# A change to a kernel

A Trainium2 kernel in raw Bass. Each change is traced through the code before it is run; then its result is given, and at the end why.

## The inputs

From the reference program:

~~~python
kernel_name = 'mk_lm_tower_d2_tok_ids768_r4_0ce7c9'
~~~

The reference program's inputs, by name, type and shape:

~~~text
x: int32 [4, 1024]
L0_tok_weight: float32 [192, 50257]
L0_attn_W_qkv: float32 [12, 16, 48]
L0_attn_b_qkv: float32 [12, 48]
L0_attn_W_out: float32 [192, 192]
L0_attn_b_out: float32 [192]
L0_ffn_router_w: float32 [192, 8]
L0_ffn_router_b: float32 [8]
L0_ffn_w1: float32 [8, 192, 512]
L0_ffn_w2: float32 [8, 192, 512]
L0_ffn_w3: float32 [8, 512, 192]
L1_attn_w_qkv: float32 [576, 192]
L1_attn_b_qkv: float32 [576]
L1_attn_w_proj: float32 [192, 192]
L1_attn_b_proj: float32 [192]
L1_attn_projection: float32 [64, 16]
L1_ffn_w_router: float32 [8, 192]
L1_ffn_expert_bias: float32 [8]
L1_ffn_Wg: float32 [8, 384, 192]
L1_ffn_Wu: float32 [8, 384, 192]
L1_ffn_Wd: float32 [8, 192, 384]
L1_ffn_sg: float32 [384, 192]
L1_ffn_su: float32 [384, 192]
L1_ffn_sd: float32 [192, 384]
~~~

## The kernel

This version passes the check below. Parts that the changes do not touch are left out, as marked.

~~~python
from contextlib import ExitStack, contextmanager
import numpy as np
import concourse.bass as bass
from concourse import mybir
F32 = mybir.dt.float32
BF16 = mybir.dt.bfloat16
I32 = mybir.dt.int32
U32 = mybir.dt.uint32
ALU = mybir.AluOpType
ACT = mybir.ActivationFunctionType
AX = mybir.AxisListType
P = 128
D = 192
DB = D - P
B, S = 4, 1024
T = B * S
NT = T // P
CT = 4
CHUNK = CT * P
TB = S // P
H, HD = 12, 16
GH = 4
NG = H // GH
GD = GH * HD
E = 8
EPS = 1e-5
SCALE0 = float(D) ** -0.5
PARTS = 3
Q_STACK = (0, 0, 1, 1, 0, 2)
K_STACK = (0, 1, 0, 1, 2, 0)
SK = len(Q_STACK) * HD
# ... lines 32 to 36 left out
START = 1
@contextmanager
def semaphores(nc):
    taken = []
    def new_sem(name, start=START):
        taken.append(nc.alloc_semaphore(name))
        if start:
            nc.sync.sem_inc(taken[-1], start)
        return taken[-1]
    yield new_sem
# ... lines 47 to 55 left out
def sems(new_sem, names):
    return {n: new_sem(n) for n in names.split()}
# ... lines 58 to 60 left out
        last = nc.vector.bn_stats(stats[:, j, :], tile)
# ... lines 62 to 64 left out
        last = nc.vector.bn_aggr(mv[:, j, :], stats[:, j, :])
# ... lines 66 to 74 left out
        last = nc.vector.tensor_scalar(normed[:, j, :], tile, mv[:, j, 0:1], tmp[:, j:j + 1],
                                       ALU.subtract, ALU.mult)
# ... lines 77 to 85 left out
def load_stacks(eng, s, b, g):
    for which, (stack, order) in enumerate(((s.q_stack, Q_STACK), (s.k_stack, K_STACK))):
        for k, part in enumerate(order):
            src = s.qk_parts[which, part, bass.ds(b * D + g * GD, GD), :]
            eng.dma_start(stack[k * HD:(k + 1) * HD, g, :, :],
                          src.rearrange("(s r) t -> r s t", r=HD)).then_inc(s.loaded[g], 16)
def embed_and_project(nc, a, s):
    with ExitStack() as ctx:
        new_sem = ctx.enter_context(semaphores(nc))
        def sb(name, shape, dt=F32):
            return ctx.enter_context(nc.sbuf_tensor("ep_" + name, shape, dt))
        h, v_nat, ps = s.h, s.v_nat, s.psum
# ... lines 98 to 114 left out
        m = sems(new_sem, "ep_ids ep_weights ep_ones ep_ident ep_qk_ps ep_v_left ep_link ep_pool_link ep_rest")
        two = {n: [new_sem(f"ep_{n}{u}") for u in range(2)] for n in
               ("var", "std", "xn", "xt_ps", "xt", "v_ps", "high", "middle", "low", "sent")}
        gathered = [new_sem(f"ep_gathered{t}", start=0) for t in range(TB)]
# ... lines 119 to 122 left out
        def _(pool):
# ... lines 124 to 129 left out
            for chunk in range(-GATHERED_AHEAD, NT // CT):
                for t in range((chunk + GATHERED_AHEAD) * CT, min((chunk + GATHERED_AHEAD + 1) * CT, NT)):
                    if t >= TB:
                        pool.wait_ge(gathered[t % TB], 16 * (t // TB))
                    pool.indirect_dma_start(out=h[:, t, :], out_offset=None, in_=a["table"],
                                            in_offset=bass.IndirectOffsetOnAxis(ap=ids[:, t:t + 1], axis=0)
                                            ).then_inc(gathered[t % TB], 16)
# ... lines 137 to 160 left out
        def _(dve):
            nc.vector.memset(xt_b[DB:DB + 1, :, :], 1.0).then_inc(m["ep_ones"], 1)
            def tiles_of(u, k):
                return [h[:, k * TB + (u * CT + j), :] for j in range(CT)]
# ... lines 165 to 175 left out
            def split(u, k, r):
# ... lines 177 to 186 left out
            def step(this, prev, nxt):
# ... lines 188 to 191 left out
                split(u, k, 0)
                if nxt:
                    normalise(*nxt, link)
                for half in range(2):
                    dve.wait_ge(two["v_ps"][u], START + 2 * k + half + 1)
                    nc.vector.tensor_copy(v_nat[:, bass.ds(k * TB + u * CT + 2 * half, 2), :],
                                          ps[:, PS_V + half, 0:2 * D].rearrange("p (t d) -> p t d", d=D)
                                          ).then_inc(m["ep_v_left"], 1)
                split(u, k, 1)
                split(u, k, 2)
# ... lines 202 to 207 left out
                act.wait_ge(two["var"][u], START + k + 1)
                nc.scalar.activation(std[:, u], var_eps[:, u], ACT.Sqrt).then_inc(two["std"][u], 1)
            def copy_xt(u, k):
                act.wait_ge(two["xt_ps"][u], START + k + 1)
                act.wait_ge(two["v_ps"][u], START + 2 * k)
                nc.scalar.copy(xt_a[:, u, :], ps[:, PS_XA, :]).then_inc(two["xt"][u], 1)
                nc.scalar.copy(xt_b[0:DB, u, :], ps[0:DB, PS_XB, :]).then_inc(two["xt"][u], 1)
            def start():
                root(0, 0)
                copy_xt(0, 0)
            def step(this, prev, nxt):
                u, k = this
                for r in range(3):
                    act.wait_ge(m["ep_qk_ps"], START + 3 * (2 * k + u) + r + 1)
                    act.wait_ge(two["middle"][u], START + 3 * k)
                    act.wait_ge(two["sent"][u], START + 64 * k)
                    nc.scalar.activation(full[:, u, r, :], ps[:, PS_QK + r, :], ACT.Identity, bias=bias[:, r:r + 1])
                    nc.scalar.activation(parts[:, u, r, 0, :], ps[:, PS_QK + r, :], ACT.Identity,
                                         bias=bias[:, r:r + 1]).then_inc(two["high"][u], 1)
                    if nxt and r == 0:
                        root(*nxt)
                if nxt:
                    copy_xt(*nxt)
            def finish():
                for u in range(2):
                    act.wait_ge(two["sent"][u], START + 64)
                load_stacks(act, s, 0, 0)
            pipeline(act, B, start, step, finish)
        @block.tensor
        def _(pe):
            pe.wait_ge(m["ep_ident"], START + 1)
            pe.wait_ge(m["ep_weights"], START + 80)
            pe.wait_ge(m["ep_ones"], START + 1)
            def transpose(u, k, prev):
                pe.wait_ge(two["xn"][u], START + k + 1)
                if prev:
                    pe.wait_ge(two["xt"][prev[0]], START + 2 * (prev[1] + 1))
                for j in range(CT):
                    nc.tensor.transpose(ps[:, PS_XA, j * P:(j + 1) * P], xn[:, u, j, 0:P], s.ident[:])
                    last = nc.tensor.transpose(ps[0:DB, PS_XB, j * P:(j + 1) * P], xn[:, u, j, P:D], s.ident[:])
                last.then_inc(two["xt_ps"][u], 1)
            def step(this, prev, nxt):
                u, k = this
                pe.wait_ge(two["xt"][u], START + 2 * (k + 1))
                for r in range(3):
                    if prev:
                        pe.wait_ge(two["high"][prev[0]], START + 3 * prev[1] + r + 1)
                    if r < 2:
                        last = nc.tensor.matmul(ps[:, PS_QK + r, :], w_a[:, r, :], xt_a[:, u, :], start=True, stop=True)
                    else:
                        last = nc.tensor.matmul(ps[:, PS_QK + r, :], w_b[:], xt_b[0:DB, u, :], start=True, stop=True)
                    last.then_inc(m["ep_qk_ps"], 1)
                for half in range(2):
                    pe.wait_ge(m["ep_v_left"], START + 2 * (2 * k + u))
                    for j in range(2):
                        toks = slice((2 * half + j) * P, (2 * half + j + 1) * P)
                        dst = ps[:, PS_V + half, j * D:(j + 1) * D]
                        nc.tensor.matmul(dst, xt_a[:, u, toks], wv_a[:], start=True, stop=False)
                        last = nc.tensor.matmul(dst, xt_b[:, u, toks], wv_b[:], start=False, stop=True)
                    last.then_inc(two["v_ps"][u], 1)
                if nxt:
                    transpose(*nxt, this)
            pipeline(pe, B, lambda: transpose(0, 0, None), step, lambda: None)
def softmax_attention(nc, s):
    with ExitStack() as ctx:
        new_sem = ctx.enter_context(semaphores(nc))
        def sb(name, shape, dt=F32):
# ... lines 275 to 298 stand in the diff
        zeros = sb("zeros", [P, D])
        zeroed, zeros_stored = (new_sem("sa_" + n) for n in ("zeroed", "zeros_stored"))
        inv_done, v_init, ones_row = (new_sem("sa_" + n)
                                      for n in ("inv_done", "v_init", "ones_row"))
        LOADS = 2 * len(Q_STACK)
# ... lines 304 to 311 stand in the diff
        def step_units(g, st, last):
            n1, n2 = g + 1, g + 2
            split, tail = [], []
            if st < STEPS - AHEAD:
                if not (last and n1 >= NG):
                    split = max_units(n1 % NG, (AHEAD + st) * PER, (AHEAD + st + 1) * PER)
            elif not (last and n2 >= NG):
                k = st - (STEPS - AHEAD)
                split = max_units(n2 % NG, k * PER, (k + 1) * PER)
            if st == 1 and g > 0:
                tail.append(("out", g - 1, 1))
            if st == TB + 1:
                tail.append(("out", g, 0))
            if st == STEPS - AHEAD + 1 and not (last and n1 >= NG):
                tail += [("rows", n1 % NG, 0), ("rows", n1 % NG, 1)]
            if st == STEPS - 1 and g == NG - 1:
                tail.append(("out", g, 1))
            return split, tail
        def order(last):
            return [u for g in range(NG) for st in range(STEPS) for part in step_units(g, st, last) for u in part]
        RING0 = len(before)
        RING = len(order(False))
        assert RING % SLOTS == 0
        place = {last: {u: n for n, u in enumerate(order(last))} for last in (False, True)}
        def turns(eng, body):
            with eng.Fori(0, B - 1) as b:
                body(b, False)
# ... lines 339 to 349 stand in the diff
                load_stacks(sp, s, 0, g)
            for n in (UNITS, UNITS + 1):
                sp.wait_ge(ring_free[n % SLOTS], START + n // SLOTS + 1)
            load_max(sp, 0, 0)
            sp.wait_ge(zeroed, START + 1)
            for x_rows, n in zip(s.x_rows, (blocks_of(1), blocks_of(2))):
                sp.dma_start(x_rows[0:n * P, :].rearrange("(n p) d -> p n d", p=P),
                             zeros[:].unsqueeze(1).to_broadcast([P, n, D])).then_inc(zeros_stored, 16)
            def sequence(b, last):
                for g in range(NG):
                    if not (last and g == NG - 1):
                        n1, b1 = ((g + 1) % NG, b + (g + 1) // NG)
                        for half in range(2):
                            r, k = uses(b, place[last][("rows", n1, half)])
                            sp.wait_ge(ring_free[r], START + k + 1)
# ... lines 365 to 371 stand in the diff
        @block.gpsimd
        def _(pool):
            nc.gpsimd.memset(v_ext[:], 0.0).then_inc(v_init, 1)
            pool.wait_ge(v_init, START + 1)
            nc.gpsimd.memset(v_ext[:, :, :, :, HD:HD + 1], 1.0).then_inc(v_init, 1)
            pool.wait_ge(v_init, START + 2)
            nc.gpsimd.memset(kst[SK:SK + 1, :, :, :], 1.0).then_inc(ones_row, 1)
            pool.wait_ge(ones_row, START + 1)
            with pool.Fori(0, B) as b:
                for g in range(NG):
                    pool.wait_ge(pv_done[g], START + STEPS * b)
                    src = v_nat[:, bass.ds(b * TB, TB), g * GD:(g + 1) * GD]
                    nc.gpsimd.tensor_copy(v_ext[:, g, :, :, 0:HD], src.rearrange("p t (s d) -> p t s d", s=GH)
                                          ).then_inc(v_ready[g], 1)
        @block.vector
# ... lines 387 to 397 stand in the diff
                                            ALU.mult).then_inc(ring_free[r], 1)
                else:
                    half = unit[2]
                    heads = slot.rearrange("p (i s w) -> p i s w", s=GH, w=W)
                    nc.vector.reciprocal(inv[:, half], heads[:, :, :, HD]).then_inc(inv_done, 1)
                    dve.wait_ge(inv_done, START + b * 2 * NG + 2 * g + half + 1)
                    dst = attn[:, bass.ds(b * TB + half * IT, IT), g * GD:(g + 1) * GD]
                    nc.vector.tensor_tensor(dst.rearrange("p i (s d) -> p i s d", s=GH), heads[:, :, :, 0:HD],
                                            inv[:, half].unsqueeze(3).to_broadcast([P, IT, GH, HD]),
                                            ALU.mult).then_inc(ring_free[r], 1)
            def combine(g, turn, n):
# ... lines 409 to 415 stand in the diff
                if unit[0] == "rows" and unit[2] == 0:
                    combine(unit[1], lambda i: (i % SLOTS, i // SLOTS), n - 1)
                consume(0, n, unit, n % SLOTS, n // SLOTS)
            def sequence(b, last):
                units = order(last)
                newest = {unit[1]: max(i for i, u in enumerate(units[:n]) if u[:2] == ("max", unit[1]))
                          for n, unit in enumerate(units) if unit[0] == "rows"}
                combine_at = {g: min(last_max + SLOTS, place[last][("rows", g, 0)]) for g, last_max in newest.items()}
                for n, unit in enumerate(units):
                    r, k = uses(b, n)
                    for g, last_max in newest.items():
                        if n == combine_at[g]:
                            combine(g, lambda i: uses(b, i), last_max)
                    if unit[0] == "rows":
                        dve.wait_ge(max_stored[unit[1]], START + 16 * (b + 1 if unit[1] == 0 else b))
                    consume(b, n, unit, r, k)
            turns(dve, sequence)
# ... lines 433 to 449 stand in the diff
                if k_half >= 2:
                    r, k = uses(b, place[last][("out", g - 1, half)])
                else:
                    r, k = uses(b - 1, place[False][("out", NG - 1, half)])
                act.wait_ge(ring_full[r], START + k + 1)
                nc.scalar.copy(out_t[:, half, :], ps[:, OUT, :]).then_inc(out_copied[half], 1)
            def sequence(b, last):
                for g in range(NG):
                    for st in range(STEPS):
                        exps(b, g, st)
                        if st == 0 and g > 0:
                            copy_out(b, g - 1, 1, last)
                        if st == TB:
                            copy_out(b, g, 0, last)
                copy_out(b, NG - 1, 1, last)
# ... lines 465 to 497 stand in the diff
                half, kt = st // TB, st % TB
                if st == 0:
# ... lines 500 to 506 stand in the diff
                last.then_inc(pv_done[g], 1)
            for n, unit in enumerate(before):
                if unit[0] == "max" and unit[2:] == (0, 0, 0):
                    pe.wait_ge(loaded[unit[1]], START + 16 * LOADS)
                if unit[0] == "rows":
# ... lines 512 to 533 stand in the diff
                                unit = left.pop(0)
                                ug = unit[1]
                                if unit[2:] == (0, 0, 0):
                                    pe.wait_ge(loaded[ug], START + 16 * LOADS * ((b if ug > g else b + 1) + 1))
                                produce(b, unit, *uses(b, n))
                                n += 1
                        for unit in tail:
                            if unit[0] == "rows":
                                pe.wait_ge(max_done[unit[1]], START + (b + 1 if unit[1] == 0 else b) + 1)
                            produce(b, unit, *uses(b, n))
                            n += 1
            turns(pe, sequence)
def close_attention(nc, a, s, layer):
    with ExitStack() as ctx:
        new_sem = ctx.enter_context(semaphores(nc))
        def sb(name, shape, dt=F32):
            return ctx.enter_context(nc.sbuf_tensor(f"ca{layer}_" + name, shape, dt))
        h, attn, ps = s.h, s.attn, s.psum
        router = a[f"w{layer}_router"]
        RB = router.shape[0] - P
        wo_a = sb("wo_a", [P, D])
        wo_b = sb("wo_b", [DB + 1, D])
        wr_a = sb("wr_a", [P, E])
        wr_b = sb("wr_b", [RB, E])
        rows = sb("rows", [P, 2, CT, D])
        rows_ta = sb("rows_ta", [P, 2, CHUNK])
        rows_tb = sb("rows_tb", [DB + 1, 2, CHUNK])
        x2 = sb("x2", [P, 2, CT, D])
        x2_ta = sb("x2_ta", [P, 2, CHUNK])
        x2_tb = sb("x2_tb", [DB + 1, 2, CHUNK])
        stats = sb("stats", [P, 2, CT, 6])
        mv = sb("mv", [P, 2, CT, 2])
        var_eps = sb("var_eps", [P, 2, CT])
        std = sb("std", [P, 2, CT])
        tmp = sb("tmp", [P, 2, CT])
        weights, ones, chain = (new_sem(f"ca{layer}_{n}") for n in ("weights", "ones", "chain"))
        two = {n: [new_sem(f"ca{layer}_{n}{u}") for u in range(2)] for n in
               ("rows", "rows_ps", "rows_act", "out_ps", "var", "std", "x2", "x2_ps", "x2_act", "x2_dve",
                "logits_ps", "logits", "kept", "added")}
        nc.all_engine_barrier()
        block = ctx.enter_context(nc.Block())
        PS_A, PS_B, PS_O, PS_XA, PS_XB, PS_L = 0, 1, 2, 4, 5, 6
        @block.sync
        def _(sp):
            for dst, src in ((wo_a[:], a[f"w{layer}_out"][0:P, :]), (wo_b[:], a[f"w{layer}_out"][P:D + 1, :]),
                             (wr_a[:], router[0:P, :]), (wr_b[:], router[P:, :])):
                sp.dma_start(dst, src).then_inc(weights, 16)
            for dst, src in s.expert_weights:
                sp.dma_start(dst, src).then_inc(s.experts_loaded, 16)
        def before(sem, u, k):
            return (sem[1], START + k) if u == 0 else (sem[0], START + k + 1)
        def tiles_of(chunk, first=0, n=CT):
            u, k = chunk
            return bass.ds(k * TB + (u * CT + first), n)
        @block.gpsimd
        def _(pool):
            def take(u, k):
                pool.wait_ge(two["rows_ps"][u], START + k)
                pool.nop(nofuse=True)
                nc.gpsimd.tensor_copy(rows[:, u], attn[:, tiles_of((u, k)), :]).then_inc(two["rows"][u], 1)
                pool.wait_ge(two["rows"][u], START + k + 1)
            def keep(u, k):
                pool.wait_ge(two["x2"][u], START + k + 1)
                pool.nop(nofuse=True)
                nc.gpsimd.tensor_copy(attn[:, tiles_of((u, k)), :], x2[:, u]).then_inc(two["kept"][u], 1)
            def step(this, prev, nxt):
                if nxt:
                    take(*nxt)
# ... lines 602 to 605 left out
        def _(dve):
# ... lines 607 to 617 left out
            def step(this, prev, nxt):
# ... lines 619 to 628 left out
                tiles = [h[:, k * TB + (u * CT + j), :] for j in range(CT)]
# ... lines 630 to 718 left out
def route(nc, a, s, layer, k_top):
    with ExitStack() as ctx:
        new_sem = ctx.enter_context(semaphores(nc))
        def sb(name, shape, dt=F32):
            return ctx.enter_context(nc.sbuf_tensor(f"ro{layer}_" + name, shape, dt))
        NBLK, KT = blocks_of(k_top), k_top * NT
        BEFORE = LEAD * layer
        ps = s.psum
# ... lines 727 to 737 left out
        scores = sb("scores", [P, NT, E])
# ... lines 739 to 755 left out
        m = {n: new_sem(f"ro{layer}_{n}") for n in
# ... lines 757 to 779 left out
        def _(act):
            act.wait_ge(m["shifted"], START + 1)
            nc.scalar.activation(exps[:], shifted[:], ACT.Exp).then_inc(m["exps"], 1)
        @block.vector
        def _(dve):
# ... lines 785 to 788 left out
            link(nc.vector.tensor_reduce(top[:], s.logits[:], AX.X, ALU.max))
# ... lines 790 to 792 left out
            link(nc.vector.tensor_reduce(total[:], exps[:], AX.X, ALU.add))
            link(nc.vector.reciprocal(total[:], total[:]))
            link(nc.vector.tensor_tensor(scores[:], exps[:], over(total[:].unsqueeze(2), te), ALU.mult))
            ranked = scores
            if layer == 1:
                dve.wait_ge(m["bias"], START + 16)
                link(nc.vector.tensor_tensor(choice[:], scores[:], over(bias[:].unsqueeze(1), te), ALU.add))
# ... lines 800 to 815 left out
            else:
                for k in range(k_top):
                    dve.wait_ge(m["chosen"], START + k + 1)
                    link(nc.vector.tensor_tensor(picked[:], scores[:], chosen[:, k], ALU.mult))
                    link(nc.vector.tensor_reduce(s.gate[:, k, :], picked[:], AX.X, ALU.add))
# ... lines 821 to 845 left out
            link(nc.vector.tensor_reduce(place_f[:], place[:], AX.X, ALU.add))
# ... lines 847 to 853 left out
            link(nc.vector.tensor_reduce(routed, reached[:], AX.X, ALU.add))
            link(nc.vector.tensor_scalar(routed, routed, float(E - 1), None, ALU.min))
            link(nc.vector.tensor_copy(s.owner[:, 0:NBLK + 2 * BEFORE], owner[:]))
def experts(nc, a, s, layer, k_top, x_rows, y_rows, out):
    with ExitStack() as ctx:
        new_sem = ctx.enter_context(semaphores(nc))
        def sb(name, shape, dt=F32):
            return ctx.enter_context(nc.sbuf_tensor(f"ex{layer}_" + name, shape, dt))
# ... lines 862 to 869 left out
        PAIRS = LAST + FIRST
        ps = s.psum
# ... lines 872 to 879 left out
        (loaded, x_ps, xt_done, half_done, gate_ps, silu_done, up_ps, g_done, g_ps, g_t_done, y_ps, y_done, stored,
         w_b_done, rows_placed) = (new_sem(f"ex{layer}_{n}") for n in (
             "loaded", "x_ps", "xt", "half", "gate_ps", "silu", "up_ps", "g", "g_ps", "g_t", "y_ps", "y", "stored",
             "w_b", "rows_placed"))
        scattered = [new_sem(f"ex{layer}_scattered{i}", start=0) for i in range(8)]
        if layer == 1:
            PAIR, BUFS = 2, 4
            ROUNDS = NT // (BUFS * PAIR)
            rows = sb("rows", [P, BUFS, k_top, PAIR, D])
            landed = [[new_sem(f"ex_landed{p}_{i}", start=0) for i in range(k_top * PAIR)] for p in range(BUFS)]
            weighted, out_stored = (new_sem("ex_" + n) for n in ("weighted", "out_stored"))
            summed = [new_sem(f"ex_summed{p}") for p in range(BUFS)]
# ... lines 892 to 931 left out
        def _(sp):
# ... lines 933 to 949 left out
            if layer == 1:
                for i in range(0, NT // PAIR, 2):
                    for p in (i % BUFS, (i + 1) % BUFS):
                        sp.wait_ge(summed[p], START + k_top * (i // BUFS + 1))
                    first, n = i * PAIR, 2 * PAIR
                    sp.dma_start(out[first * P:(first + n) * P, :].rearrange("(t p) d -> p t d", p=P),
                                 s.h[:, first:first + n, :]).then_inc(out_stored, 16)
# ... lines 957 to 978 left out
        def _(dve):
# ... lines 980 to 1004 left out
            def mix(n):
# ... lines 1006 to 1008 left out
                pair = slice(n * PAIR, (n + 1) * PAIR)
                for k in range(k_top):
                    weight = s.gate[:, k, pair].unsqueeze(2).to_broadcast([P, PAIR, D])
                    nc.vector.tensor_tensor(rows[:, p, k], rows[:, p, k], weight, ALU.mult).then_inc(weighted, 1)
                for k in range(k_top):
                    dve.wait_ge(weighted, START + k_top * n + k + 1)
                    dve.wait_ge(summed[p], START + k_top * c + k)
                    nc.vector.tensor_tensor(s.h[:, pair, :], s.h[:, pair, :], rows[:, p, k], ALU.add
# ... lines 1017 to 1121 left out
def relu_attention(nc, a, s, y_rows):
    with ExitStack() as ctx:
        new_sem = ctx.enter_context(semaphores(nc))
        def sb(name, shape, dt=F32):
            return ctx.enter_context(nc.sbuf_tensor("ra_" + name, shape, dt))
        h, attn, ps = s.h, s.attn, s.psum
        V1 = HD + 1
        HH = H // 2
        PAIRS = H // 2
        PA = P // (2 * HD)
        FA = 2 * PA * M_FEAT
        FB = H * M_FEAT - FA
        NORM = float(HD) ** -0.25
        CTX, SLOTS = 4, 3
        PS_XA, PS_XB = 6, 3
        OUT = (7, 6)
# ... lines 1138 to 1161 left out
        landed = [[new_sem(f"ra_landed{u}_{j}", start=0) for j in range(CT)] for u in range(2)]
        mixed = [new_sem(f"ra_mixed{u}") for u in range(2)]
        weights, ones, halved, chain, inv_done = (new_sem("ra_" + n) for n in
                                                  ("weights", "ones", "halved", "chain", "inv_done"))
        ring_full, ring_act, ring_dve = ([new_sem(f"ra_{n}{i}") for i in range(SLOTS)]
                                         for n in ("ring_full", "ring_act", "ring_dve"))
        var, ln_std, normed, xt_full, xt = ([new_sem(f"ra_{n}{u}") for u in range(2)] for n in
                                            ("var", "std", "normed", "xt_full", "xt"))
        context_full, context_ready, accumulated = (new_sem("ra_" + n) for n in
                                                    ("context_full", "context_ready", "accumulated"))
        out_full = [new_sem(f"ra_out_full{i}") for i in range(2)]
        out_free = [new_sem(f"ra_out_free{i}") for i in range(2)]
        nc.all_engine_barrier()
        block = ctx.enter_context(nc.Block())
        UNITS = ([("qk", r, "act") for r in range(3)] + [("v", i, "act") for i in range(CT)] + [("qf", p, "dve") for p in range(PAIRS)]
                 + [("kf", i, "dve") for i in range(2 * CT)])
        assert 2 * len(UNITS) % SLOTS == 0
        PER_BODY = 2 * len(UNITS) // SLOTS
        def readers(eng, n_last):
            return [sum(1 for n in range(n_last) if n % SLOTS == i and UNITS[n % len(UNITS)][2] == eng)
                    for i in range(SLOTS)]
        TOTAL = {eng: readers(eng, 2 * len(UNITS)) for eng in ("act", "dve")}
        ring_free = {"act": ring_act, "dve": ring_dve}
        def at(kind, i, u):
            return u * len(UNITS) + [x[:2] for x in UNITS].index((kind, i))
        def full(b, n):
            return ring_full[n % SLOTS], START + PER_BODY * b + n // SLOTS + 1
        def left(b, n):
            eng = UNITS[n % len(UNITS)][2]
            return ring_free[eng][n % SLOTS], START + TOTAL[eng][n % SLOTS] * b + readers(eng, n + 1)[n % SLOTS]
        def wait_left(eng, b, numbers):
            newest = {(UNITS[n % len(UNITS)][2], n % SLOTS): n for n in sorted(numbers)}
            for n in newest.values():
                eng.wait_ge(*left(b, n))
# ... lines 1196 to 1202 left out
        def _(pool):
            nc.gpsimd.memset(context[:], 0.0).then_inc(ones, 1)
            pool.wait_ge(ones, START + 1)
            nc.gpsimd.memset(v_ext[:, :, :, :, HD:V1], 1.0).then_inc(ones, 1)
            for t in range(NT):
                u, k = t // CT % 2, t // TB
# ... lines 1209 to 1214 left out
        def _(dve):
# ... lines 1216 to 1219 left out
            def features(b, n, dst):
                dve.wait_ge(*full(b, n))
                nc.vector.tensor_scalar(dst, ps[:, n % SLOTS, 0:dst.shape[-1]], 0.0, KERNEL_EPS, ALU.max, ALU.add
                                        ).then_inc(ring_dve[n % SLOTS], 1)
            def tiles_of(u, k):
                return [h[:, k * TB + (u * CT + j), :] for j in range(CT)]
            def close_experts(u, k, link):
                for j in range(CT):
                    dve.wait_ge(landed[u][j], 16 * (k + 1))
                chunk = bass.ds(k * TB + u * CT, CT)
# ... lines 1230 to 1245 left out
            def step(this, prev, nxt):
# ... lines 1247 to 1249 left out
                for i in range(2):
                    dve.wait_ge(out_full[i], START + TB // 2 * k)
                for p in range(PAIRS):
                    features(k, at("qf", p, u), q_feat[:, p, u * CHUNK:(u + 1) * CHUNK])
                for j in range(CT):
                    dve.wait_ge(accumulated, START + TB * k + max(u * CT + j - 1, 0))
                    features(k, at("kf", 2 * j, u), k_feat[:, j % 2, 0:FA])
                    features(k, at("kf", 2 * j + 1, u), k_feat[:, j % 2, FA:])
# ... lines 1258 to 1260 left out
            def copy_contexts(k):
                dve.wait_ge(accumulated, START + TB * (k + 1))
# ... lines 1263 to 1271 left out
            def divide(k):
                for t in range(TB):
                    i = t % 2
                    dve.wait_ge(out_full[i], START + TB // 2 * k + t // 2 + 1)
                    heads = ps[:, OUT[i], 0:H * V1].rearrange("p (h v) -> p h v", v=V1)
                    nc.vector.reciprocal(inv[:, i, :], heads[:, :, HD]).then_inc(inv_done, 1)
                    dve.wait_ge(inv_done, START + TB * k + t + 1)
                    nc.vector.tensor_tensor(attn[:, k * TB + t, :].rearrange("p (h d) -> p h d", d=HD),
                                            heads[:, :, 0:HD], inv[:, i, :].unsqueeze(2).to_broadcast([P, H, HD]),
# ... lines 1281 to 1283 left out
        def _(act):
# ... lines 1285 to 1293 left out
            def step(this, prev, nxt):
                u, k = this
                for n, (kind, i, eng) in enumerate(UNITS):
                    if eng != "act":
                        continue
                    n += u * len(UNITS)
                    slot = n % SLOTS
                    act.wait_ge(*full(k, n))
                    if kind == "qk":
                        ins = nc.scalar.activation(qk[:, u, i, :], ps[:, slot, :], ACT.Identity,
                                                   bias=half_bias[:, i:i + 1], scale=NORM)
                    else:
                        ins = nc.scalar.copy(v_ext[:, u, i, :, 0:HD],
                                             ps[:, slot, 0:D].rearrange("p (h d) -> p h d", d=HD))
                    ins.then_inc(ring_act[slot], 1)
# ... lines 1309 to 1317 left out
        def _(pe):
            pe.wait_ge(weights, START + 112)
            pe.wait_ge(halved, START + 2)
            def slot_left(b, n):
                slot = n % SLOTS
                for eng in ("act", "dve"):
                    count = readers(eng, n)[slot]
                    if n >= SLOTS:
                        if UNITS[(n - SLOTS) % len(UNITS)][2] == eng:
                            pe.wait_ge(ring_free[eng][slot], START + TOTAL[eng][slot] * b + count)
                    else:
                        pe.wait_ge(ring_free[eng][slot], START + TOTAL[eng][slot] * b)
            def unit(b, u, kind, i):
                n = at(kind, i, u)
                slot = n % SLOTS
                slot_left(b, n)
                if kind == "qk":
                    nc.tensor.matmul(ps[:, slot, :], w_a[:, i, :], xt_a[:, u, :], start=True, stop=False)
                    last = nc.tensor.matmul(ps[:, slot, :], w_b[:, i, :], xt_b[0:DB, u, :], start=False, stop=True)
                elif kind == "v":
                    toks = slice(i * P, (i + 1) * P)
                    nc.tensor.matmul(ps[:, slot, 0:D], xt_a[:, u, toks], wv_a[:], start=True, stop=False)
                    last = nc.tensor.matmul(ps[:, slot, 0:D], xt_b[:, u, toks], wv_b[:], start=False, stop=True)
                elif kind == "qf":
                    if i < PA:
                        last = nc.tensor.matmul(ps[:, slot, :], feat_a[:, i * P:(i + 1) * P], qk[:, u, 0, :],
                                                start=True, stop=True)
                    else:
                        last = nc.tensor.matmul(ps[:, slot, :], feat_b[:, 0, (i - PA) * P:(i - PA + 1) * P],
                                                qk[:, u, 2, :], start=True, stop=True)
                else:
                    toks = slice(i // 2 * P, (i // 2 + 1) * P)
                    if i % 2 == 0:
                        last = nc.tensor.matmul(ps[:, slot, 0:FA], qk[:, u, 1, toks], feat_a[:], start=True, stop=True)
                    else:
                        last = nc.tensor.matmul(ps[:, slot, 0:FB], qk[:, u, 2, toks], feat_b[:, 1, :],
                                                start=True, stop=True)
                last.then_inc(ring_full[slot], 1)
            def accumulate(b, u, j):
                t = u * CT + j
                needed = [at("kf", 2 * j, u), at("kf", 2 * j + 1, u)]
                if j == 0:
                    needed += [at("v", i, u) for i in range(CT)]
# ... lines 1361 to 1363 left out
                for p in range(PAIRS):
                    bank, col = p // (PAIRS // 2), p % (PAIRS // 2) * HH * V1
                    heads = slice(bank * HH, (bank + 1) * HH)
                    last = nc.tensor.matmul(ps[:, CTX + bank, col:col + HH * V1], k_feat[:, j % 2, p * P:(p + 1) * P],
                                            v_ext[:, u, j, heads, :].rearrange("p h v -> p (h v)"),
                                            start=(t == 0 and col == 0), stop=(t == TB - 1), skip_group_check=True)
                last.then_inc(accumulated, 1)
            def transpose(u, k, this):
                pe.wait_ge(normed[u], START + k + 1)
                if this:
                    pe.wait_ge(xt[this[0]], START + 2 * (this[1] + 1))
                    pe.wait_ge(out_free[1], START + TB // 2 * this[1])
                for j in range(CT):
                    nc.tensor.transpose(ps[:, PS_XA, j * P:(j + 1) * P], xn[:, u, j, 0:P], s.ident[:])
                    last = nc.tensor.transpose(ps[0:DB, PS_XB, j * P:(j + 1) * P], xn[:, u, j, P:D], s.ident[:])
                last.then_inc(xt_full[u], 1)
            def outputs(k, nxt):
                pe.wait_ge(context_ready, START + k + 1)
                wait_left(pe, k, [at("qf", p, u) for p in range(PAIRS) for u in range(2)])
                for t in range(TB):
                    i = t % 2
                    pe.wait_ge(out_free[i], START + TB // 2 * k + t // 2)
                    if t == 1 and nxt:
                        pe.wait_ge(xt[nxt[0]], START + 2 * (nxt[1] + 1))
                    for p in range(PAIRS):
                        bank = p // (PAIRS // 2)
                        last = nc.tensor.matmul(ps[:, OUT[i], bank * HH * V1:(bank + 1) * HH * V1],
# ... lines 1391 to 1393 left out
            def step(this, prev, nxt):
# ... lines 1395 to 1400 left out
                wait_left(pe, k, [at("qk", i, u) for i in range(3)])
# ... lines 1402 to 1405 left out
                for j in range(CT):
# ... lines 1407 to 1409 left out
                    elif u == 0:
                        transpose(*nxt, this)
                    accumulate(k, u, j)
                if u == 1:
                    if nxt:
                        transpose(*nxt, this)
                    outputs(k, nxt)
# ... lines 1417 to 1420 left out
def expert_weights(nc, a, layer):
    up_a, up_b, down = (a[f"e{layer}_{n}"] for n in ("up_a", "up_b", "down"))
    with ExitStack() as ctx:
        new_sem = ctx.enter_context(semaphores(nc))
        def sb(name, shape):
            return ctx.enter_context(nc.sbuf_tensor(f"w_e{layer}_{name}", shape, F32))
        tiles = sb("up_a", up_a.shape), sb("up_b", [P] + list(up_b.shape[2:])), sb("down", down.shape)
        full, half = tiles[0], tiles[1]
        loads = [(full[:, 0], up_a[:, 0]), (full[0:DB, 1], up_a[DB:P, 1]), (full[DB:P, 1], up_b[:, 1]),
                 (half[DB:P], up_b[:, 0]), (half[0:DB], up_a[0:DB, 1]), (tiles[2][:], down)]
        yield tiles, loads, new_sem(f"experts{layer}_loaded")
def tower(nc, a, out):
    with ExitStack() as ctx:
        def sb(name, shape, dt=F32):
            return ctx.enter_context(nc.sbuf_tensor(name, shape, dt))
# ... lines 1436 to 1449 left out
        with (semaphores(nc) as new_sem, nc.sbuf_tensor("v_nat", [P, NT, D], F32) as s.v_nat,
              nc.sbuf_tensor("q_stack", [SK + 1, NG, GH, S], BF16) as s.q_stack,
              nc.sbuf_tensor("k_stack", [SK + 1, NG, GH, S], BF16) as s.k_stack):
            s.loaded = [new_sem(f"stacks_loaded{g}") for g in range(NG)]
# ... lines 1454 to 1463 left out
def _layouts(x, L0_tok_weight, L0_attn_W_qkv, L0_attn_b_qkv, L0_attn_W_out, L0_attn_b_out, L0_ffn_router_w,
# ... lines 1465 to 1473 left out
    for hd in range(H):
        at = slice(hd * HD, (hd + 1) * HD)
        for k in range(3):
            blocks[k, at, at] = L0_attn_W_qkv[hd, :, k * HD:(k + 1) * HD]
    bq, bk, bv = (np.asarray(L0_attn_b_qkv)[:, k * HD:(k + 1) * HD].reshape(D) for k in range(3))
    q1, k1, v1 = (np.asarray(L1_attn_w_qkv)[k * D:(k + 1) * D].T for k in range(3))
    bq1, bk1, bv1 = (np.asarray(L1_attn_b_qkv)[k * D:(k + 1) * D] for k in range(3))
    feat = np.zeros((H, HD, H, M_FEAT), f)
    for hd in range(H):
        feat[hd, :, hd, :] = np.asarray(L1_attn_projection).T
    feat = feat.reshape(D, H * M_FEAT)
    feat_b = np.zeros((2, P, (H - P // HD) * M_FEAT), f)
    feat_b[0, :DB] = feat[P:, P // HD * M_FEAT:]
    feat_b[1, DB:] = feat[P:, P // HD * M_FEAT:]
# ... lines 1488 to 1492 left out
    return {
# ... lines 1494 to 1507 left out
        "feat_a": np.ascontiguousarray(feat[:P, :P // HD * M_FEAT]),
# ... lines 1509 to 1527 left out
~~~

## The check

Each version is built for the chip and then run in the instruction-level simulator with its race detector on. The run must end, and the outputs must be finite and agree with the reference within bounds. A version can fail by a data race, a semaphore race, a deadlock, NaN or inf, wrong values, a read of memory that it has not written, or a refusal by the build. The simulator fills memory that was never written with NaN and refuses most reads of bytes that still belong to an earlier tile.

## Change 1, to the kernel above

~~~diff
--- before.py
+++ after.py
@@ -275,24 +275,28 @@
             return ctx.enter_context(nc.sbuf_tensor("sa_" + name, shape, dt))
         ps, v_nat, attn = s.psum, s.v_nat, s.attn
         HALF = 512
-        SLOTS = 3
-        OUT = 4 + SLOTS
+        SCORES = 3
+        SLOTS, WIDE = 2, 2
+        RING_AT = SCORES
+        OUT = RING_AT + SLOTS * WIDE
         STEPS = 2 * TB
+        HEADS_BATCH = NG * GH * STEPS
         W = 32
         IT = HALF // P
         qst, kst, loaded = s.q_stack, s.k_stack, s.loaded
         v_ext = sb("v_ext", [P, NG, TB, GH, W])
         probs = sb("probs", [P, 2, GH, HALF])
         out_t = sb("out_t", [P, 2, HALF])
-        half_max = sb("half_max", [P, NG, GH, TB, 2])
-        row_max = sb("row_max", [P, NG, GH, TB])
+        half_max = sb("half_max", [P, NG, 2, TB, GH])
+        row_max = sb("row_max", [P, NG, TB, GH])
         max_rows = sb("max_rows", [HD, NG, 2, P], BF16)
         inv = sb("inv", [P, 2, IT, GH])
         max_dram = nc.dram_tensor("max_rows_dram", [NG, GH * TB, P], BF16, kind="Internal").ap()
         def per_group(name):
             return [new_sem(f"sa_{name}{g}") for g in range(NG)]
         max_stored, max_loaded, v_ready = map(per_group, ("max_stored", "max_loaded", "v_ready"))
-        scores_done, exp_done, pv_done, max_done = map(per_group, ("scores_done", "exp_done", "pv_done", "max_done"))
+        pv_done, max_done = map(per_group, ("pv_done", "max_done"))
+        scores_done, exp_done = (new_sem("sa_" + n) for n in ("scores_done", "exp_done"))
         ring_full = [new_sem(f"sa_ring_full{r}") for r in range(SLOTS)]
         ring_free = [new_sem(f"sa_ring_free{r}") for r in range(SLOTS)]
         out_copied = [new_sem(f"sa_out_copied{r}") for r in range(2)]
@@ -304,8 +308,8 @@
         nc.all_engine_barrier()
         block = ctx.enter_context(nc.Block())
         def max_units(g, first, last):
-            return [("max", g, k // (2 * TB), k // 2 % TB, k % 2) for k in range(first, last)]
-        UNITS = GH * TB * 2
+            return [("max", g, WIDE * (k // (2 * TB)), k // 2 % TB, k % 2) for k in range(first, last)]
+        UNITS = GH // WIDE * TB * 2
         AHEAD = 5
         PER = UNITS // STEPS
         before = max_units(0, 0, UNITS) + [("rows", 0, 0), ("rows", 0, 1)] + max_units(1, 0, AHEAD * PER)
@@ -339,11 +343,14 @@
             body(B - 1, True)
         def uses(b, n):
             return (RING0 + n) % SLOTS, RING // SLOTS * b + (RING0 + n) // SLOTS
+        def score_bank(g, st, hd):
+            return (GH * (STEPS * g + st) + hd) % SCORES
+        assert GH * STEPS * NG % SCORES == 0
         def load_max(sp, g, b):
             sp.dma_start(max_dram[g].rearrange("(u k) t -> k u t", u=2), max_rows[:, g, :, :]).then_inc(max_stored[g], 16)
             sp.wait_ge(max_stored[g], START + 16 * (b + 1))
-            sp.dma_start(qst[SK:SK + 1, g, :, :].rearrange("o s t -> o (s t)"),
-                         max_dram[g].rearrange("(o k) t -> o (k t)", o=1)).then_inc(max_loaded[g], 16)
+            sp.dma_start(qst[SK:SK + 1, g, :, :].rearrange("o s (q t) -> o s q t", t=P),
+                         max_dram[g].rearrange("(o q s) t -> o s q t", o=1, s=GH)).then_inc(max_loaded[g], 16)
         @block.sync
         def _(sp):
             for g in range(1, NG):
@@ -365,7 +372,7 @@
                             sp.nop(nofuse=True)
                         load_max(sp, n1, b1)
                     if not last:
-                        sp.wait_ge(scores_done[g], START + 2 * STEPS * (b + 1))
+                        sp.wait_ge(scores_done, START + HEADS_BATCH * b + GH * STEPS * (g + 1))
                         load_stacks(sp, s, b + 1, g)
             turns(sp, sequence)
             sp.wait_ge(zeros_stored, START + 32)
@@ -387,11 +394,12 @@
         def _(dve):
             def consume(b, n, unit, r, k):
                 kind, g = unit[0], unit[1]
-                slot = ps[:, 4 + r, :]
+                at = RING_AT + WIDE * r
+                slot = ps[:, at, :]
                 dve.wait_ge(ring_full[r], START + k + 1)
                 if kind == "max":
                     hd, qt, half = unit[2:]
-                    nc.vector.tensor_reduce(half_max[:, g, hd, qt, half:half + 1], slot, AX.X,
+                    nc.vector.tensor_reduce(half_max[:, g, half, qt, hd:hd + WIDE], ps[:, at:at + WIDE, :], AX.X,
                                             ALU.max).then_inc(ring_free[r], 1)
                 elif kind == "rows":
                     nc.vector.tensor_scalar(max_rows[:, g, unit[2], :], slot[0:HD, 0:P], -1.0, None,
@@ -409,7 +417,7 @@
                 for i in range(n - SLOTS + 1, n + 1):
                     r, k = turn(i)
                     dve.wait_ge(ring_free[r], START + k + 1)
-                nc.vector.tensor_tensor(row_max[:, g], half_max[:, g, :, :, 0], half_max[:, g, :, :, 1],
+                nc.vector.tensor_tensor(row_max[:, g], half_max[:, g, 0], half_max[:, g, 1],
                                         ALU.max).then_inc(max_done[g], 1)
             nc.vector.memset(zeros[:], 0.0).then_inc(zeroed, 1)
             for n, unit in enumerate(before):
@@ -433,17 +441,17 @@
         @block.scalar
         def _(act):
             def exps(b, g, st):
-                for pair in range(2):
-                    act.wait_ge(scores_done[g], START + 2 * STEPS * b + 2 * st + pair + 1)
-                    if pair == 0:
+                for hd in range(GH):
+                    act.wait_ge(scores_done, START + HEADS_BATCH * b + GH * (STEPS * g + st) + hd + 1)
+                    if hd == 0:
                         if st >= 2:
                             act.wait_ge(pv_done[g], START + STEPS * b + st - 1)
                         elif g > 0:
                             act.wait_ge(pv_done[g - 1], START + STEPS * b + STEPS - 1 + st)
                         else:
                             act.wait_ge(pv_done[NG - 1], START + STEPS * b)
-                    nc.scalar.activation(probs[:, st % 2, 2 * pair:2 * pair + 2, :], ps[:, 2 * pair:2 * pair + 2, :],
-                                         ACT.Exp, scale=SCALE0).then_inc(exp_done[g], 1)
+                    nc.scalar.activation(probs[:, st % 2, hd, :], ps[:, score_bank(g, st, hd), :],
+                                         ACT.Exp, scale=SCALE0).then_inc(exp_done, 1)
             def copy_out(b, g, half, last):
                 act.wait_ge(pv_done[g], START + STEPS * b + TB * (half + 1))
                 k_half = 2 * g + half
@@ -465,33 +473,36 @@
             turns(act, sequence)
         @block.tensor
         def _(pe):
-            def scores(b, g, st, pair, follows):
+            def scores(b, n, first):
+                st, hd = n // GH, n % GH
+                g, st = st // STEPS, st % STEPS
                 half, kt = st // TB, st % TB
-                if pair == 0 and st == 0:
+                if hd == 0 and st == 0:
                     pe.wait_ge(loaded[g], START + 16 * LOADS * (b + 1))
                     pe.wait_ge(max_loaded[g], START + 16 * (b + 1))
-                if follows is not None:
-                    pe.wait_ge(exp_done[follows[0]], START + follows[1] + pair + 1)
-                for hd in (2 * pair, 2 * pair + 1):
-                    last = nc.tensor.matmul(ps[:, hd, :], kst[:, g, hd, kt * P:(kt + 1) * P],
-                                            qst[:, g, hd, half * HALF:(half + 1) * HALF], start=True, stop=True)
-                last.then_inc(scores_done[g], 1)
+                if n >= SCORES or not first:
+                    pe.wait_ge(exp_done, START + HEADS_BATCH * b + n - SCORES + 1)
+                nc.tensor.matmul(ps[:, score_bank(g, st, hd), :], kst[:, g, hd, kt * P:(kt + 1) * P],
+                                 qst[:, g, hd, half * HALF:(half + 1) * HALF], start=True, stop=True
+                                 ).then_inc(scores_done, 1)
             def produce(b, unit, r, k):
                 kind, g = unit[0], unit[1]
                 pe.wait_ge(ring_free[r], START + k)
+                at = RING_AT + WIDE * r
                 if kind == "max":
                     hd, qt, half = unit[2:]
-                    last = nc.tensor.matmul(ps[:, 4 + r, :], qst[0:SK, g, hd, qt * P:(qt + 1) * P],
-                                            kst[0:SK, g, hd, half * 512:(half + 1) * 512], start=True, stop=True)
+                    for i in range(WIDE):
+                        last = nc.tensor.matmul(ps[:, at + i, :], qst[0:SK, g, hd + i, qt * P:(qt + 1) * P],
+                                                kst[0:SK, g, hd + i, half * 512:(half + 1) * 512], start=True, stop=True)
                 elif kind == "rows":
-                    heads = row_max[:, g].rearrange("p s t -> p (s t)")
-                    last = nc.tensor.transpose(ps[0:HD, 4 + r, 0:P], heads[:, unit[2] * HD:(unit[2] + 1) * HD],
+                    heads = row_max[:, g].rearrange("p t s -> p (t s)")
+                    last = nc.tensor.transpose(ps[0:HD, at, 0:P], heads[:, unit[2] * HD:(unit[2] + 1) * HD],
                                                s.ident[:])
                 else:
                     half = unit[2]
                     pe.wait_ge(out_copied[half], START + NG * b + g + 1)
                     for i in range(IT):
-                        last = nc.tensor.transpose(ps[:, 4 + r, i * P:(i + 1) * P],
+                        last = nc.tensor.transpose(ps[:, at, i * P:(i + 1) * P],
                                                    out_t[:, half, i * P:(i + 1) * P], s.ident[:])
                 last.then_inc(ring_full[r], 1)
             def times_v(b, g, st):
@@ -500,7 +511,7 @@
                     pe.wait_ge(v_ready[g], START + b + 1)
                 if kt == 0:
                     pe.wait_ge(out_copied[1 - half], START + NG * b + g + half)
-                pe.wait_ge(exp_done[g], START + 2 * STEPS * b + 2 * st + 2)
+                pe.wait_ge(exp_done, START + HEADS_BATCH * b + GH * (STEPS * g + st + 1))
                 for hd in range(GH):
                     last = nc.tensor.matmul(ps[hd * W:(hd + 1) * W, OUT, :], v_ext[:, g, kt, hd, :],
                                             probs[:, st % 2, hd, :], start=(kt == 0), stop=(kt == TB - 1))
@@ -512,22 +523,23 @@
                     pe.wait_ge(max_done[unit[1]], START + 1)
                 produce(0, unit, n % SLOTS, n // SLOTS)
             pe.wait_ge(ones_row, START + 1)
-            for pair in range(2):
-                scores(0, 0, 0, pair, None)
-            ORDER = ("scores", "maxima", "scores", "maxima", "maxima", "outputs", "maxima")
+            SCORES_AHEAD = GH + 2
+            for n in range(SCORES_AHEAD):
+                scores(0, n, True)
+            ORDER = ("score", "score", "outputs", "score", "maxima", "score", "maxima")
             def sequence(b, last):
                 n = 0
                 for g in range(NG):
                     for st in range(STEPS):
                         split, tail = step_units(g, st, last)
-                        final = last and g == NG - 1 and st == STEPS - 1
-                        nb, ng, nst = (b, g, st + 1) if st + 1 < STEPS else (b + (g + 1) // NG, (g + 1) % NG, 0)
-                        pair, left = 0, list(split)
+                        ahead, left = GH * (STEPS * g + st) + SCORES_AHEAD, list(split)
                         for what in ORDER:
-                            if what == "scores":
-                                if not final:
-                                    scores(nb, ng, nst, pair, (g, 2 * STEPS * b + 2 * st))
-                                pair += 1
+                            if what == "score":
+                                if ahead < HEADS_BATCH:
+                                    scores(b, ahead, False)
+                                elif not last:
+                                    scores(b + 1, ahead - HEADS_BATCH, False)
+                                ahead += 1
                             elif what == "outputs":
                                 times_v(b, g, st)
                             elif left:
~~~

### Trace

1. The diff, hunk by hunk.
- Constants: SCORES=3, SLOTS=2, WIDE=2, RING_AT=3, OUT=3+4=7, HEADS_BATCH=3*4*16=192.
- `half_max` becomes [P,NG,2,TB,GH] and `row_max` [P,NG,TB,GH]. `scores_done` and `exp_done` become single semaphores.
- `max_units` yields head pairs, with UNITS=4//2*8*2=32.
- `score_bank` is added. `load_max` reads DRAM as (q s).
- SP waits on the global `scores_done` before refilling the stacks.
- DVE reduces two banks per max unit and `combine` is re-indexed.
- ACT does one exp per head, in banks 0..2.
- PE `scores` takes a running n; `produce` does two matmuls per max unit; `times_v` has a new wait.
- PE prologue issues 6 scores, with a new ORDER of 4 scores, 1 outputs and 2 maxima.

2. PSUM map. Scores use banks 0,1,2, ring slot 0 uses 3,4, ring slot 1 uses 5,6, and OUT is 7. That is eight banks with no overlap. Each matmul writes 512 fp32, one bank, as the Trainium skill's PSUM page demands. 192 % 3 = 0, so `score_bank` agrees across batches.

3. Ring counts. PER=32//16=2 and AHEAD*PER=10. `before` has 32+2+10=44 units. A non-last batch has 3*(32+2+2)=108 units and 108%2=0. At st=0 `split` is units 10,11; at st=10 units 30,31; at st=11..15 it is units 0..9 of the group after. Two "maxima" per step drain both, so `n` in PE stays with `place`. Does SP's first wait still fit? n=32,33 gives START+17 on slots 0 and 1, the two rows units. It fits.

4. Max layout. Destination `half_max[:, g, half, qt, hd:hd+WIDE]` is [P,2]; source `ps[:, at:at+2, :]` is [P,2,512], reduced on X. The Trainium skill (advanced details) says one instruction may read several PSUM banks. hd takes 0 and 2, so all four heads are filled. The row transpose puts row t*4+s into `max_rows`; DRAM row u*16+k equals that number; the load `"(o q s) t -> o s q t"` puts it at head s, columns q*128+t. The values land where they should.

5. Does `combine` still see every `half_max` write? It waits on `ring_free` for the last two units, which lie in the two different slots, and the counts cover all earlier uses. In the last batch rows follow the last max of group 2 directly, and `min(last_max + SLOTS, place...)` handles that. Closed.

6. Bank reuse by scores. Score n waits for `exp_done >= START + 192*b + n - 2`, which means exp n-3 is done, the last reader of that bank. `probs` halves: exp of step st waits `pv_done` through step st-2. Those are ordered. Stack refill: SP waits for 64*(g+1) scores of the batch, the last reader of group g's stacks. Ordered too.

7. Prologue, for deadlock. Scores 0..2 are free; 3,4,5 need exps 0,1,2. ACT's exps(0,0,0) wait `pv_done[NG-1] >= START`, true at once. At step 0 of PE, score 6 needs exp 3, and score 7 needs exp 4, which is step 1 head 0; its `pv_done[2]` wait is also START. These proceed.

8. Middle step, st≥1 inside a group. The first score is 4st+6, needing exp 4st+3, which is step st. The second is 4st+7, needing exp 4st+4, step st+1 head 0. ACT lets that run at `pv_done[g] >= START + 16b + st`, meaning times_v through st-1. Those are issued already, so the second score may precede `outputs`.

9. Group boundary, g=0, st=15. The second score needs exp of (g=1, st=0, hd=0). ACT waits `pv_done[0] >= START + 16b + 15 + 0`: times_v through st=14. Already issued, so it passes. The `copy_out(b, g - 1, 1, last)` needing all 16 comes after exps(b,1,0), so it does not stand in front.

10. Batch boundary: does the same hold at b=0, g=2, st=15? `ahead` = 4*(32+15)+6 = 194. The first score is `scores(b + 1, 2, False)`: it waits `exp_done >= START + 192 + 0`, all exps of batch 0. Exps of (2,15) need `pv_done[2] >= START+14`, and their last score, 191, was issued at st=14. Passes. The second score is `scores(1, 3, False)`: it waits `exp_done >= START + 192 + 3 - 3 + 1 = START + 193`.

11. Who gives increment 193? exp (b=1, g=0, st=0, hd=0). For g=0 and st<2 the branch is `act.wait_ge(pv_done[NG - 1], START + STEPS * b)`, that is START+16. `pv_done[2]` gets one increment per `times_v`, so it stands at START+15 until `times_v(0, 2, 15)`. Before that, ACT must also pass `copy_out(b, NG - 1, 1, last)`, whose first line waits `pv_done[2] >= START + 0 + 8*2 = START+16`. Both need times_v of step 15.

12. Where is that `times_v`? ORDER is `("score", "score", "outputs", ...)`, so it is the third item on PE's queue, behind the second score. The PE queue holds at `exp_done >= START+193`; ACT holds at `pv_done[2] >= START+16`. No other engine increments either semaphore. The old order used exps of the current step only and had no such edge. The cycle is closed on every schedule, at the end of the first trip of `Fori`.

13. Remaining places. At g=2, st=14, score (1,0) needs `loaded[0]` and `max_loaded[0]` for batch 1; rows of group 0 go out at st=12, so SP can deliver. `copy_out` for b=0 uses uses(-1, ...): for half 1, n=107 gives (151//2)-54=21, START+22 on slot 1, met by the 22 prologue uses. Neither blocks earlier. Line ranges left out inside `combine` and `times_v` hold nothing that could move `outputs` ahead of the second score.

14. Weighing. Banks, layouts and WAR guards close. The one fault is the six-score lead against the batch-boundary waits on ACT; it is certain and reached in batch 0. The forecast is that the run will stop with PE and ACT waiting on each other.

Verdict before the run: it deadlocks (chance of passing: 3 in 100).

### Result

The version deadlocked.

~~~text
DeadlockException: Deadlock detected!
simulate(): machine quiescent with 8 timeline(s) still parked — deadlock:
  Core 0: PE waits for ACT, ACT waits for PE.
  The program has branches, so an instruction said to be still to come may never run.
  Core 0: PE is stuck at I-5031 (Matmult, kernel.py:485): sa_exp_done (Sem119) is 193 and must be >= 194. ACT I-2066 (Activation, kernel.py:453) adds 1 on each pass of its loop, and ACT is stuck in that loop at I-2943; 383 more instructions would add to it.
  Core 0: ACT is stuck at I-2943 (RegisterAlu, just before kernel.py:463): sa_pv_done2 (Sem114) is 16 and must be >= 17. PE I-4571 (Matmult, kernel.py:516) adds 1 on each pass of its loop, and PE is stuck in that loop at I-5031; 31 more instructions would add to it.
  Core 0: DVE is stuck at I-1880 (TensorReduce, kernel.py:402): sa_ring_full1 (Sem121) is 75 and must be >= 76. PE I-3591 (Matmult, kernel.py:495) adds 1 on each pass of its loop, and PE is stuck in that loop at I-5031; 85 more instructions would add to it.
  Core 0: PL is stuck at I-12170 (FusedRegOps, just before kernel.py:391): sa_pv_done2 (Sem114) is 16 and must be >= 17. PE I-4571 (Matmult, kernel.py:516) adds 1 on each pass of its loop, and PE is stuck in that loop at I-5031; 31 more instructions would add to it.
  Core 0: SP is stuck at I-1150 (EventSemaphore, just before kernel.py:350): sa_ring_free1 (Sem123) is 75 and must be >= 91. DVE I-1485 (TensorRe
~~~

## Trying a fix

Steps 10 to 12 found it. PE's `sa_exp_done` at 193, wanting 194, is `scores(1, 3, False)`; ACT's `sa_pv_done2` at 16, wanting 17, needs `times_v(0, 2, 15)`, queued behind it. `outputs` must precede the second score; the six-score lead can stay.

~~~diff
--- before.py
+++ after.py
@@ -527,5 +527,5 @@
             for n in range(SCORES_AHEAD):
                 scores(0, n, True)
-            ORDER = ("score", "score", "outputs", "score", "maxima", "score", "maxima")
+            ORDER = ("score", "outputs", "score", "score", "maxima", "score", "maxima")
             def sequence(b, last):
                 n = 0
~~~

At the boundary the first score needs only exp 191, and `times_v` needs only exps of its own step. Then `sa_pv_done2` reaches 17, so ACT can copy the output and run the next batch's exps. Four scores and two maxima per step remain, so the counts and ring order stay. The `out_copied` waits at st 0 and 8 still precede nothing they need. Most of batch 1 and all later batches were never reached, so a hidden race there is the main risk. Chance of passing: 88 in 100.

The patched version passed the check.

The run confirms that the deadlock is gone and no fault showed behind it; the patched version was not run on a chip. It cures the fault, with more order than needed: "`outputs` must precede the second score" holds, with six ahead, only at the last step of a non-last batch. Elsewhere steps 8 and 9 let that score go first, and the patch gives up this overlap. The lead, banks and pairs stay.

## Why change 1 failed

The deciding rule comes from the code and the message: a queue blocked on a semaphore cannot reach its own later increment. Before the change, the `exp_done` wait of each look-ahead score asked only for exps of the current step, which need nothing queued behind it.

A chip would likely hang too (not run), since the waits are real instructions and the Trainium skill's page on debugging hangs lists an unsatisfiable set of semaphore waits as a cause.

The trace in hindsight. The forecast of the trace was right, and steps 10 to 12 decided it. Step 11 named both ACT waits; ACT stops at the one in `copy_out`, which comes first. The message bears out that nothing blocks earlier, as steps 7 to 9 and 13 argued. Step 13 speaks of left-out ranges in `combine` and `times_v`, which is false: those lines stand in the printed kernel and the diff, as does the `ORDER` loop, so nothing rested on unseen code. The patched version supports the bank map, the max layout and the ring counts of steps 2 to 6 as far as the simulator checks them.

To carry over. When a producer is made to run further ahead of its consumer, follow each look-ahead wait across the group and batch boundaries. Check that the consumer's extra waits there, such as a closing copy, do not need an item queued behind the look-ahead on the same engine.
